# A change to a kernel

A Trainium2 kernel in raw Bass. Each change is traced through the code before it is run; then its result is given, and at the end why.

## The inputs

The reference program's inputs, by name, type and shape:

~~~text
x: float32 [8, 512, 256]
ctx_1024: float32 [8, 1024, 256]
mask_BxSxS2_bk1: bool [8, 512, 1024]
L0_xattn_Wq: float32 [256, 256]
L0_xattn_bq: float32 [256]
L0_xattn_Wk: float32 [256, 256]
L0_xattn_bk: float32 [256]
L0_xattn_Wv: float32 [256, 256]
L0_xattn_bv: float32 [256]
L0_xattn_Wo: float32 [256, 256]
L0_xattn_bo: float32 [256]
L0_ffn_Ws1: float32 [256, 1024]
L0_ffn_bs1: float32 [1024]
L0_ffn_Ws2: float32 [512, 256]
L0_ffn_bs2: float32 [256]
L0_ffn_We1: float32 [12, 256, 1536]
L0_ffn_be1: float32 [12, 1536]
L0_ffn_We2: float32 [12, 768, 256]
L0_ffn_be2: float32 [12, 256]
L0_ffn_Wr: float32 [256, 12]
L0_ffn_br: float32 [12]
~~~

## The kernel

This version passes the check below. Parts that the changes do not touch are left out, as marked.

~~~python
import concourse.bass as bass
from concourse import mybir
from contextlib import ExitStack
FP32, FP16, BF16 = mybir.dt.float32, mybir.dt.float16, mybir.dt.bfloat16
I32, U32, U8 = mybir.dt.int32, mybir.dt.uint32, mybir.dt.uint8
ALU, ACT, AX = mybir.AluOpType, mybir.ActivationFunctionType, mybir.AxisListType
P = 128
B, TQ, TK, D = 8, 512, 1024, 256
H, DH = 16, 16
LEFT = 2
QT = TQ // P
DT = D // P
N = B * TQ
NT = N // P
KC = 256
# ... lines 16 to 25 left out
class Path:
    ONCE = ("cleared", "extras", "began")
    LEFT_OVER = ("scattered", "rows_out", "ratio", "meta_link", "meta")
    ONLY_MASKED = ("mask_loaded", "mask_ready", "negm", "odd_last", "xn2_saved")
    def __init__(self, nc, ctx, name, chunks, buffers, masked, before=None):
# ... lines 31 to 33 left out
        self.per = dict(
            x_loaded=16, ctx_loaded=16 * c, res_loaded=16, mask_loaded=16, mask_ready=1,
            ln1_link=2, ve1=1, rstd1=1, xn_ready=1, xT_mm=2, xT_set=2, q_mm=2, qh=2, ql=2,
# ... lines 37 to 42 left out
            picks_ready=1, rank_mm=1, place_link=5, scattered=16 * 2 * QT, rows_out=1, ratio=1, meta_link=2, meta=2,
            words_loaded=32, summed=QT - 1, odd_link=2,
            odd_last=1, worst=1, began=1, cleared=1, extras=16 * 2 * (buffers + max(buffers, c)))
        if before is None:
            self.passed = ctx.enter_context(nc.semaphore(f"{name}_passed"))
            self.sem = {n: ctx.enter_context(nc.semaphore(f"{name}_{n}")) for n in self.per}
            self.ahead = dict(self.per, scattered=0)
# ... lines 50 to 54 left out
    def start_ahead(self, eng):
        for n, s in self.sem.items():
            if self.ahead[n]:
                eng.sem_inc(s, self.ahead[n])
    def until(self, eng, name, count, alone=False):
        if isinstance(count, int) and count <= 0:
            return
        eng.wait_ge(self.sem[name], count + self.ahead[name])
        if alone and not isinstance(count, int):
# ... lines 64 to 72 stand in the diff
    sem, until, of, sem_per = path.sem, path.until, path.of, path.per
    def sb(name, shape, dt):
        return ctx.enter_context(nc.sbuf_tensor(f"{path.name}_{name}", shape, dt))
    xbuf = sb("xbuf", [P, QT, D], FP32)
    xres = sb("xres", [P, QT, D], FP32)
    xn = sb("xn", [P, QT, D], FP32)
    stats = sb("stats", [P, QT, 6], FP32)
    mv = sb("mv", [P, QT, 2], FP32)
    rstd = sb("rstd", [P, QT], FP32)
    xT = sb("xT", [P, DT, TQ], FP32)
    qh = sb("qh", [P, DT, TQ], FP16)
    ql = sb("ql", [P, DT, TQ], FP16)
    cbuf = sb("cbuf", [P, 2, D], FP32)
    cT = sb("cT", [P, DT, KC], FP32)
    kh = sb("kh", [P, DT, KC], FP16)
    kl = sb("kl", [P, DT, KC], FP16)
    nk = max(NB, C)
    NV = C if general else 3
    Qs = [sb(f"Qs{u}", [P, NPAIR, TQ], FP16) for u in range(NB)]
    Kz = [sb(f"Kz{u}", [P, NPAIR, 2, KC], FP16) for u in range(nk)]
    V = [sb(f"V{u}", [P, 2, H, 32], FP32) for u in range(NV)]
# ... lines 94 to 101 left out
    onT = sb("onT", [P, DT, TQ], FP32)
# ... lines 103 to 105 left out
    x2T = sb("x2T", [P, DT, TQ], FP32)
# ... lines 107 to 130 left out
    psS = [ctx.enter_context(nc.psum_tensor(f"{path.name}_psS{i}", [P, 512], FP32)) for i in range(2)]
    psT = [ctx.enter_context(nc.psum_tensor(f"{path.name}_psT{i}", [P, 512], FP32)) for i in range(2)]
    psV = [ctx.enter_context(nc.psum_tensor(f"{path.name}_psV{i}", [P, 512], FP32)) for i in range(2)]
    psM = [ctx.enter_context(nc.psum_tensor(f"{path.name}_psM{i}", [P, 512], FP32)) for i in range(2)]
# ... lines 135 to 143 left out
    def vs(b, c):
        return V[c if general else b % NV]
    def xn2_of(b):
        return xn2 if general else keep["xn2"][:, b * QT:(b + 1) * QT, :]
    def real(b):
        return 0 <= b < B
    def left_over(b):
        return not general and b >= B - LEFT
# ... lines 152 to 154 left out
    def _(sp):
# ... lines 156 to 160 left out
        def load_ctx(b, i):
            until_sp("cT_mm", of("cT_mm", b, i))
            sp.dma_start(cbuf[:], c_v[b, path.chunks[i]]).then_inc(sem["ctx_loaded"], 16)
        def load_res(b):
            until_sp("acc_done", of("acc_done", b, 0))
            until_sp("xn2_ready", of("xn2_ready", b, 0))
            sp.dma_start(xres[:], x_v[b]).then_inc(sem["res_loaded"], 16)
        def write_q(b):
            until_sp("qs_loaded", of("qs_loaded", b, 0))
            for part, (tile, done) in enumerate(((qh, "qh"), (ql, "ql"))):
                until_sp(done, of(done, b, DT))
                sp.dma_start(qstk[part].rearrange("(o p) q -> p o q", p=P), tile[:]).then_inc(sem["qstk_w"], 16)
        def stack_q(b):
            until_sp("qstk_w", of("qstk_w", b, 32))
            until_sp("st_mm", of("st_mm", b - NB + 1, 0))
            for j in range(2):
                for s, part in enumerate((0, 1, 0)):
                    r = 64 * j + DH * s
                    src = qstk[part].rearrange("(t j r) q -> j r t q", j=2, r=DH)
                    sp.dma_start(qs(b)[r:r + DH, :, :], src[j]).then_inc(sem["qs_loaded"], 16)
                r = 64 * j + 48
                sp.dma_start(qs(b)[r:r + 1, :, :], scratch["zero_row"][:, 0:NPAIR, :]).then_inc(sem["qs_loaded"], 16)
        def write_k(b, i):
            n = sem_per["kz_loaded"] // C
            until_sp("kz_loaded", of("kz_loaded", b, n * i))
            for part, (tile, done) in enumerate(((kh, "kh"), (kl, "kl"))):
                until_sp(done, of(done, b, i + 1))
                sp.dma_start(kstk[part].rearrange("(o p) k -> p o k", p=P), tile[:]).then_inc(sem["kstk_w"], 16)
        def stack_k(b, i):
            until_sp("kstk_w", of("kstk_w", b, 32 * (i + 1)))
            until_sp("st_mm", of("st_mm", b - NB + 1, 0))
            for j in range(2):
                for s, part in enumerate((0, 0, 1)):
                    r = 64 * j + DH * s
                    src = kstk[part].rearrange("(t j r) k -> j r t k", j=2, r=DH)
                    sp.dma_start(kz(b, i)[r:r + DH, :, j, :], src[j]).then_inc(sem["kz_loaded"], 16)
# ... lines 197 to 228 left out
        if general:
            extra_rows()
            until_sp("extras", sem_per["extras"])
            with sp.Fori(0, B) as b:
# ... lines 233 to 235 left out
                for i in range(C):
                    load_ctx(b, i)
                    if i == 0:
                        load_res(b)
                        write_q(b)
                        stack_q(b)
                    write_k(b, i)
                    stack_k(b, i)
                max_rows(b)
                save_xn2(b)
            until_sp("xn2_saved", of("xn2_saved", B, 0))
            return
# ... lines 248 to 268 stand in the diff
        until_sp("extras", sem_per["extras"])
        for b in range(-2, B + 1):
            slot(b)
    @block.tensor
    def _(pe):
        held = [None, None]
        down = dict(b=0, n=0, end=0)
        across = dict(b=0, n=0, end=0, share=0, turn=0)
        def one_score():
            if across["n"] < across["end"]:
                scores(across["b"], across["n"])
                across["n"] += 1
        def one_score_T():
            if down["n"] < down["end"]:
                scores_T(down["b"], down["n"])
                down["n"] += 1
        def step():
            if general:
                return
            one_score_T()
            i = across["turn"]
            across["turn"] = i + 1
            for _ in range(across["share"] * (i + 1) // 4 - across["share"] * i // 4):
                one_score()
        def misc(what, b, reader, k=1):
            bank = MISC[what]
            if held[bank]:
# ... lines 296 to 303 stand in the diff
                mm.then_inc(sem[done], 1)
                step()
        def product(out, left, right):
            for dt in range(DT):
                mm = nc.tensor.matmul(out, left(dt), right(dt), start=(dt == 0), stop=(dt == DT - 1))
# ... lines 309 to 317 stand in the diff
            for dt in range(DT):
                for t in range(2):
                    mm = nc.tensor.transpose(ps[:, dt * KC + t * P:dt * KC + (t + 1) * P],
                                             cbuf[:, t, dt * P:(dt + 1) * P], keep["ident"][:])
            mm.then_inc(sem["cT_mm"], 1)
        def q_proj(b, o):
            until(pe, "xT_set", of("xT_set", b, 2))
            ps = misc(f"Q{o}", b, "ql", o + 1)
            nc.tensor.matmul(ps[:], keep["Wq"][:, 0, o * P:(o + 1) * P], xT[:, 0, :], start=True, stop=False)
            step()
            nc.tensor.matmul(ps[:], keep["Wq"][:, 1, o * P:(o + 1) * P], xT[:, 1, :], start=False, stop=True)\
                .then_inc(sem["q_mm"], 1)
        def k_proj(b, i):
            until(pe, "cT_set", of("cT_set", b, i + 1))
            ps = misc("K", b, "kl", i + 1)
            for o in range(DT):
                if o:
                    step()
                mm = product(ps[:, o * KC:(o + 1) * KC], w_cols("Wk", o * P, P), lambda dt: cT[:, dt, :])
            mm.then_inc(sem["k_mm"], 1)
        def v_proj(b, i):
            ps = misc("V", b, "v_ready", i + 1)
            for t in range(2):
                if t:
                    step()
                mm = product(ps[:, t * D:(t + 1) * D], lambda dt: cT[:, dt, t * P:(t + 1) * P], w_cols("Wv", 0, D))
            mm.then_inc(sem["v_mm"], 1)
# ... lines 345 to 362 left out
        def m_T(b):
            if C == 1:
                until(pe, "max_done", of("max_done", b, 32))
            else:
                until(pe, "negm", of("negm", b, 1))
            ps = misc("mT", b, "mT_ready")
            for t in range(QT):
                mm = nc.tensor.transpose(ps[0:H, t * P:(t + 1) * P], negm[:, t, :], keep["ident"][:])
            mm.then_inc(sem["mT_mm"], 1)
# ... lines 372 to 385 left out
        def weighted(b, k):
            g, kb = k // (2 * C), k % (2 * C)
            until(pe, "exp_done", of("exp_done", b, 4 * k + 4))
            if k == 0:
                until(pe, "v_ready", of("v_ready", b, C))
            if kb == 0:
                until(pe, "oT_ready", of("oT_ready", b, g - 1))
            for i in range(4):
                mm = nc.tensor.matmul(psV[g % 2][32 * i:32 * i + 32, :], vs(b, kb // 2)[:, kb % 2, 4 * g + i, :],
                                      PT[:, (4 * k + i) % NPT, :], start=(kb == 0), stop=(kb == 2 * C - 1),
                                      skip_group_check=True)
            mm.then_inc(sem["pv_mm"], 1)
        def o_X(b, g):
            until(pe, "oT_ready", of("oT_ready", b, g + 1))
            ps = misc(f"oX{g}", b, "on_ready", g + 1)
            for t in range(QT):
                mm = nc.tensor.transpose(ps[:, t * P:(t + 1) * P], oT[:, g % 2, t * P:(t + 1) * P], keep["ident"][:])
            mm.then_inc(sem["oX_mm"], 1)
        def on_T(b):
            until(pe, "on_ready", of("on_ready", b, GROUPS))
            transposes("onT", b, on, "onT_mm", "onT_set")
        def o_proj(b, k):
            until(pe, "onT_set", of("onT_set", b, 2))
            ps = misc(f"O{k}", b, "x1_done", k + 1)
            for j in range(2):
                if j:
                    step()
# ... lines 413 to 415 left out
        def x2_T(b):
            until(pe, "xn2_ready", of("xn2_ready", b, 1))
            transposes("x2T", b, xn2_of(b), "x2T_mm", "x2_set")
        def router(b):
            until(pe, "x2_set", of("x2_set", b, 2))
            ps = misc("R", b, "rt_link")
            for t in range(QT):
                mm = product(ps[:, t * E:(t + 1) * E], lambda dt: x2T[:, dt, t * P:(t + 1) * P], w_cols("Wr", 0, E))
            mm.then_inc(sem["r_mm"], 1)
        def rank(b):
            until(pe, "picks_ready", of("picks_ready", b, 1))
            ps = misc("rank", b, "place_link", 2)
            for t in range(QT + 1):
                for s in range(min(t + 1, QT)):
                    left = keep["below"] if s == t else keep["ones16"]
                    mm = nc.tensor.matmul(ps[:, t * E:(t + 1) * E], left[:], picks[:, s, :], start=(s == 0),
                                          stop=(s == min(t, QT - 1)))
            mm.then_inc(sem["rank_mm"], 1)
# ... lines 434 to 440 stand in the diff
                        q_proj(b, 0)
                        q_proj(b, 1)
                    k_proj(b, i)
                    v_proj(b, i)
                stacks_ready(b)
                for n in range(32 * C):
                    scores(b, n)
                m_T(b)
                for k in range(UNITS):
                    for i in range(4):
                        scores_T(b, 4 * k + i)
                    weighted(b, k)
                    if k % (2 * C) == 2 * C - 1:
                        o_X(b, k // (2 * C))
                on_T(b)
                o_proj(b, 0)
                o_proj(b, 1)
                x2_T(b)
                router(b)
                rank(b)
            return
        def slot(b):
            def begin(k):
# ... lines 464 to 555 stand in the diff
                                 stop=True).then_inc(sem["odd_last"], 1)
        for b in range(-2, B + 2):
            slot(b)
    @block.scalar
    def _(act):
        def copy_T(what, dst, b, dt, done):
            nc.scalar.activation(dst[:, dt, :], psM[MISC[f"{what}{dt}"]][:], ACT.Copy).then_inc(sem[done], 1)
        def set_xT(b, dt):
            until(act, "q_mm", of("q_mm", b, 0))
            until(act, "xT_mm", of("xT_mm", b, dt + 1))
            copy_T("xT", xT, b, dt, "xT_set")
        def set_cT(b, i):
            until(act, "v_mm", of("v_mm", b, i))
            until(act, "cT_mm", of("cT_mm", b, i + 1))
            nc.scalar.activation(cT[:].rearrange("p a k -> p (a k)"), psM[MISC["cT"]][:], ACT.Copy).then_inc(sem["cT_set"], 1)
        def q_high(b, o):
            until(act, "qstk_w", of("qstk_w", b, 0))
            until(act, "q_mm", of("q_mm", b, o + 1))
            nc.scalar.activation(qh[:, o, :], psM[MISC[f"Q{o}"]][:], ACT.Identity, bias=keep["bqk"][:, o:o + 1])\
                .then_inc(sem["qh"], 1)
        def k_high(b, i):
            until(act, "kstk_w", of("kstk_w", b, 32 * i))
            until(act, "k_mm", of("k_mm", b, i + 1))
            for o in range(DT):
                ins = nc.scalar.activation(kh[:, o, :], psM[MISC["K"]][:, o * KC:(o + 1) * KC], ACT.Identity,
                                           bias=keep["bqk"][:, 2 + o:3 + o])
            ins.then_inc(sem["kh"], 1)
        def max_T(b):
            until(act, "m_rows", of("m_rows", b, 0))
            until(act, "mT_mm", of("mT_mm", b, 1))
            nc.scalar.activation(mT16[:], psM[MISC["mT"]][0:H, :], ACT.Copy).then_inc(sem["mT_ready"], 1)
        def exps(b, k, these=range(4)):
            for i in these:
                n = 4 * k + i
                until(act, "st_mm", of("st_mm", b, n + 1))
                if i == 0:
                    until(act, "pv_mm", of("pv_mm", b, k + 1 - NPT // 4))
                nc.scalar.activation(PT[:, n % NPT, :], psT[n % 2][:], ACT.Exp).then_inc(sem["exp_done"], 1)
        def out_T(b, g):
            until(act, "oX_mm", of("oX_mm", b, g - 1))
            until(act, "pv_mm", of("pv_mm", b, 2 * C * (g + 1)))
            nc.scalar.activation(oT[:, g % 2, :], psV[g % 2][:], ACT.Copy).then_inc(sem["oT_ready"], 1)
        def set_onT(b, dt):
            until(act, "o_mm", of("o_mm", b, 0))
            until(act, "onT_mm", of("onT_mm", b, dt + 1))
            copy_T("onT", onT, b, dt, "onT_set")
# ... lines 602 to 610 left out
        if general:
            with act.Fori(0, B) as b:
                for dt in range(DT):
                    set_xT(b, dt)
                for i in range(C):
                    set_cT(b, i)
                    if i == 0:
                        q_high(b, 0)
                        q_high(b, 1)
                    k_high(b, i)
                max_T(b)
                for k in range(UNITS):
                    exps(b, k)
                    if k % (2 * C) == 2 * C - 1:
                        out_T(b, k // (2 * C))
                for dt in range(DT):
                    set_onT(b, dt)
                for dt in range(DT):
                    set_x2T(b, dt)
# ... lines 630 to 689 stand in the diff
    def _(dve):
        ahead = dict(b=None, n=0, left=0)
        def one_maximum():
            if ahead["left"]:
                maximum(ahead["b"], ahead["n"])
                ahead.update(n=ahead["n"] + 1, left=ahead["left"] - 1)
        def moments(b, src, st, mom, link):
            for t in range(QT):
                ins = nc.vector.bn_stats(st[:, t, :], src[:, t, :])
# ... lines 699 to 703 left out
        def normalise(src, mom, rs, dst):
            for t in range(QT):
                ins = nc.vector.tensor_scalar(dst[:, t, 0:D], src[:, t, :], mom[:, t, 0:1], rs[:, t:t + 1],
                                              ALU.subtract, ALU.mult)
            return ins
        def ln1_moments(b):
            until(dve, "x_loaded", of("x_loaded", b, 16), alone=True)
            moments(b, xbuf, stats, mv, "ln1_link")
        def ln1(b):
            until(dve, "rstd1", of("rstd1", b, 1))
            until(dve, "xT_mm", of("xT_mm", b, 0))
            normalise(xbuf, mv, rstd, xn).then_inc(sem["xn_ready"], 1)
        def q_low(b, o):
            until(dve, "qstk_w", of("qstk_w", b, 0))
            until(dve, "qh", of("qh", b, o + 1))
            nc.vector.scalar_tensor_tensor(ql[:, o, :], psM[MISC[f"Q{o}"]][:], keep["bqk"][:, o:o + 1], qh[:, o, :],
                                           ALU.add, ALU.subtract).then_inc(sem["ql"], 1)
        def k_low(b, i):
            until(dve, "kstk_w", of("kstk_w", b, 32 * i))
            until(dve, "kh", of("kh", b, i + 1))
            for o in range(DT):
                ins = nc.vector.scalar_tensor_tensor(kl[:, o, :], psM[MISC["K"]][:, o * KC:(o + 1) * KC],
                                                     keep["bqk"][:, 2 + o:3 + o], kh[:, o, :], ALU.add, ALU.subtract)
            ins.then_inc(sem["kl"], 1)
        def v_bias(b, i):
            until(dve, "pv_mm", of("pv_mm", b - (0 if general else NV - 1), 0))
            until(dve, "v_mm", of("v_mm", b, i + 1))
            for t in range(2):
                ins = nc.vector.tensor_tensor(vs(b, i)[:, t, :, 0:DH],
                                              psM[MISC["V"]][:, t * D:(t + 1) * D].rearrange("p (h r) -> p h r", h=H),
                                              keep["bv"][:].rearrange("p (h r) -> p h r", h=H), ALU.add)
            ins.then_inc(sem["v_ready"], 1)
        def maximum(b, n):
# ... lines 737 to 740 left out
            src = psS[n % 2][:].rearrange("p (j k) -> p j k", j=2)
            if C == 1:
                nc.vector.tensor_reduce(negm[:, t, 2 * p:2 * p + 2], src, AX.X, ALU.max,
                                        negate=True).then_inc(sem["max_done"], 1)
            else:
                nc.vector.tensor_reduce(mx[:, t, 2 * p:2 * p + 2, c], src, AX.X, ALU.max).then_inc(sem["max_done"], 1)
# ... lines 747 to 751 left out
        def normalised_out(b, g):
            k = MISC[f"oX{g}"]
            until(dve, "oX_mm", of("oX_mm", b, g + 1))
            src = psM[k][:].rearrange("p (t i r) -> p t i r", t=QT, i=4)
            until(dve, "on_ready", of("on_ready", b, g))
            nc.vector.reciprocal(rec[:], src[:, :, :, DH]).then_inc(sem["rec"], 1)
            until(dve, "rec", of("rec", b, g + 1))
            if g == 0:
                until(dve, "onT_mm", of("onT_mm", b, 0))
            dst = on[:].rearrange("p t (h r) -> p t h r", h=H)[:, :, 4 * g:4 * g + 4, :]
            nc.vector.tensor_tensor(dst, src[:, :, :, 0:DH], rec[:].unsqueeze(3).to_broadcast([P, QT, 4, DH]),
                                    ALU.mult).then_inc(sem["on_ready"], 1)
        def residual(b, k):
            until(dve, "res_ready", of("res_ready", b, 1))
            until(dve, "o_mm", of("o_mm", b, k + 1))
            dst = xres[:, 2 * k:2 * k + 2, :].rearrange("p t d -> p (t d)")
            nc.vector.tensor_tensor(dst, psM[MISC[f"O{k}"]][:], dst, ALU.add).then_inc(sem["x1_done"], 1)
        def ln2_moments(b):
            until(dve, "x1_done", of("x1_done", b, 2), alone=True)
            moments(b, xres, stats2, mv2, "ln2_link")
        def ln2(b):
            until(dve, "rstd2", of("rstd2", b, 1))
            if general:
                until(dve, "x2T_mm", of("x2T_mm", b, 0))
                until(dve, "xn2_saved", of("xn2_saved", b, 0))
                until(dve, "rows_out", of("rows_out", b, 0))
            normalise(xres, mv2, rstd2, xn2_of(b)).then_inc(sem["xn2_ready"], 1)
        def logits(b):
            until(dve, "r_mm", of("r_mm", b, 1))
# ... lines 781 to 791 stand in the diff
            ins.then_inc(sem["rt_link"], 1)
# ... lines 793 to 798 stand in the diff
                                              keep["iota_e"][:].unsqueeze(1).to_broadcast([P, QT, E]),
                                              keep["topf"][:, bass.ds(b * QT, QT), k:k + 1].to_broadcast([P, QT, E]), ALU.is_equal)
            ins.then_inc(sem["rt_link"], 1)
            until(dve, "rt_link", of("rt_link", b, 5))
            until(dve, "rank_mm", of("rank_mm", b, 0))
            nc.vector.tensor_tensor(picks[:], keep["pick"][:, 0, bass.ds(b * QT, QT), :],
                                    keep["pick"][:, 1, bass.ds(b * QT, QT), :], ALU.add).then_inc(sem["picks_ready"], 1)
        def places(b):
            until(dve, "rank_mm", of("rank_mm", b, 1))
            ranks = psM[MISC["rank"]]
# ... lines 809 to 822 left out
            if left_over(b):
# ... lines 824 to 826 left out
            until(dve, "rows_out", of("rows_out", b, 0))
# ... lines 828 to 842 left out
        if general:
            with dve.Fori(0, B) as b:
# ... lines 845 to 847 left out
                ln1_moments(b)
                ln1(b)
                for i in range(C):
                    if i == 0:
                        q_low(b, 0)
                        q_low(b, 1)
                    k_low(b, i)
                    v_bias(b, i)
# ... lines 856 to 858 left out
                for g in range(GROUPS):
                    normalised_out(b, g)
                residual(b, 0)
                residual(b, 1)
                ln2_moments(b)
                ln2(b)
                logits(b)
                route(b)
                places(b)
            return
        def slot(b):
            def begin(k):
                if real(b + 1):
                    ahead.update(b=b + 1, n=sum(SCORES[:k]), left=SCORES[k])
# ... lines 873 to 936 stand in the diff
    def _(pool):
        def rstd_of(b, mom, link, rs, done, half):
            until(pool, link, of(link, b, 2))
            until(pool, done, of(done, b, 0), alone=True)
            nc.gpsimd.tensor_scalar(rs[:], mom[:, :, 1], EPS, None, ALU.add).then_inc(sem[half], 1)
            until(pool, half, of(half, b, 1))
            nc.gpsimd.tensor_tensor(rs[:], rs[:], keep["minus_half"][:], ALU.pow).then_inc(sem[done], 1)
        def res_bias(b):
# ... lines 945 to 948 left out
        def keep_x1(b):
            until(pool, "x1_done", of("x1_done", b, 2))
            for t in range(QT):
                ins = nc.gpsimd.tensor_tensor(keep["acc"][:, bass.ds(b * QT + t, 1), :].rearrange("p o d -> p (o d)"),
                                              xres[:, t, :], keep["bs2"][:], ALU.add)
            ins.then_inc(sem["acc_done"], 1)
# ... lines 955 to 977 left out
        def rows_out(b):
            until(pool, "scattered", of("scattered", b + 1, 0))
            pool.sem_inc(sem["rows_out"], 1)
        def sum_words(b):
            until(pool, "words_loaded", of("words_loaded", b, 32))
            nc.gpsimd.tensor_tensor(sums[:], words[:, 0, :], words[:, 1, :], ALU.add).then_inc(sem["summed"], 1)
            for t in range(2, QT):
                until(pool, "summed", of("summed", b, t - 1))
                nc.gpsimd.tensor_tensor(sums[:], sums[:], words[:, t, :], ALU.add).then_inc(sem["summed"], 1)
        def rstd1(b):
            rstd_of(b, mv, "ln1_link", rstd, "rstd1", "ve1")
        def rstd2_(b):
            rstd_of(b, mv2, "ln2_link", rstd2, "rstd2", "ve2")
        if general:
            nc.gpsimd.memset(xn2[:, :, D + 4:DX], 0.0)
        else:
            rstd1(0)
# ... lines 995 to 998 left out
        for tile in V:
# ... lines 1000 to 1002 left out
        if general:
            with pool.Fori(0, B) as b:
                rstd1(b)
                res_bias(b)
                rstd2_(b)
                keep_x1(b)
                meta(b)
                scatter(b)
# ... lines 1011 to 1030 stand in the diff
    ctx.close()
def setup(nc, ctx, io, keep, scratch, path_list):
    inner = ExitStack()
    def sb(name, shape, dt):
        return inner.enter_context(nc.sbuf_tensor(f"setup_{name}", shape, dt))
    def sem(name):
        return ctx.enter_context(nc.semaphore(f"setup_{name}"))
    names = ["Wq", "Wk", "Wv", "Wo"]
    raw = [sb(f"raw{w}", [P, DT, D], FP32) for w in names]
# ... lines 1040 to 1093 left out
    def _(pe):
# ... lines 1095 to 1098 left out
        for i in range(4):
            if i >= 2:
                pe.wait_ge(w_set, i - 1)
            for dt in range(DT):
                for o in range(DT):
# ... lines 1104 to 1123 left out
def keep_tensors(nc, ctx):
# ... lines 1125 to 1127 left out
    for w, n in (("Wq", D), ("Wk", D), ("Wv", D), ("Wo", D), ("Wr", E)):
        keep[w] = sb(w, [P, DT, n], FP32)
# ... lines 1130 to 1152 left out
def scratch_tensors(nc):
    def dram(name, shape, dt):
        return nc.dram_tensor(name, shape, dt).ap()
    return dict(qstk=dram("qstk", [2, D, TQ], FP16), kstk=dram("kstk", [2, D, KC], FP16),
# ... lines 1157 to 1166 left out
W1COLS, WCOLS = DT * 2 * HR, DT * 2 * HR + EX_PAIRS * D
# ... lines 1168 to 1171 left out
class Stage:
    def __init__(self, nc, ctx, name, pairs):
        self.pairs = pairs
        self.banks = 4 if pairs % 4 == 0 else 3
        self.per = dict(x_loaded=16, xT_mm=1, xh=1, xl=1, h_mm=pairs, gelu=pairs, act=pairs, acth=pairs,
                        actl=pairs, y_mm=1, y_ready=1, meta_loaded=16, w_link=1, w_set=1, t_link=2, t_set=1, y_scaled=1, added=16 * NBT, row_done=1)
        self.ahead = dict(self.per, added=0)
# ... lines 1179 to 1185 left out
def feed_forward(nc, io, keep, scratch, shared, expert):
# ... lines 1187 to 1222 left out
    raw_s1 = st[1][:, 0:DT * 2 * HS].rearrange("p (t f) -> p t f", t=DT)
    raw_s2 = st[1][:, DT * 2 * HS:DT * 2 * HS + SH_PAIRS * D].rearrange("p (t d) -> p t d", t=SH_PAIRS)
    s1 = [sb(f"s1{x}", [P, DT, 2 * HS], FP16) for x in "hl"]
# ... lines 1226 to 1229 left out
    w1 = [[part[:, 0:W1COLS].rearrange("p (t f) -> p t f", t=DT) for part in wx[u]] for u in range(2)]
# ... lines 1231 to 1235 left out
    xh = sb("xh", [P, DT, NB], FP16)
    xl = sb("xl", [P, DT, NB], FP16)
# ... lines 1238 to 1275 left out
    def experts(eng, before, body, piece=None):
        eng.wait_ge(table_ready, 1)
        def one(half, u, n, at, last):
# ... lines 1279 to 1281 left out
            def own(t, beside=None):
                with eng.If(t < n):
                    body(e, u, nc.s_assert_within(at + t, 0, NBLK - 1, skip_runtime_bounds_check_because=
                                               "t < n, and an expert's last block is within all experts' blocks"), beside)
            lead = 0
            if piece and (not last or u == 0):
                lead = PIECES // EX_PAIRS
                with eng.Fori(0, lead) as t:
                    def beside(j):
                        piece(e + 1, half + (1 + u), 1 - u, at, t * EX_PAIRS + j, j == 0)
                    own(t, beside)
                    with eng.If(t >= n):
                        for j in range(EX_PAIRS):
                            beside(j)
# ... lines 1296 to 1313 left out
    shared_parts = [(s1[0][:, dt, :], s1[1][:, dt, :], raw_s1[:, dt, :]) for dt in range(DT)]
# ... lines 1315 to 1317 left out
    def _(sp):
# ... lines 1319 to 1322 left out
        def load_shared(m):
            until(shared, "xT_mm", of(shared, "xT_mm", m))
# ... lines 1325 to 1351 left out
        def load_rows(n):
            until(expert, "xT_mm", of(expert, "xT_mm", n))
# ... lines 1354 to 1362 left out
        experts(sp, None, lambda e, u, n, beside: load_rows(n + 1))
# ... lines 1364 to 1366 left out
    def _(pool):
# ... lines 1368 to 1396 left out
        def load_weights(e, u):
            pool.dma_start(st[u][:, 0:W1COLS].rearrange("p (t f) -> p t f", t=DT),
# ... lines 1399 to 1412 left out
        def add_rows(e, u, n, beside):
# ... lines 1414 to 1432 left out
    def _(pe):
# ... lines 1434 to 1437 left out
        def row_transposes(stage, m):
            stage.until(pe, "x_loaded", of(stage, "x_loaded", m, 16))
            stage.until(pe, "xl", of(stage, "xl", m))
            for dt in range(DT):
# ... lines 1442 to 1444 left out
            mm.then_inc(stage.sem["xT_mm"], 1)
        def ffn(stage, m, wa, wb, more):
            n = stage.pairs
            stage.until(pe, "xl", of(stage, "xl", m, 1))
            for j in range(n):
                stage.until(pe, "act", of(stage, "act", m, j + 1 - stage.banks))
                for half in range(2):
                    lo = (half * n + j) * P
                    terms = [(wa[0], xh), (wa[0], xl), (wa[1], xh)]
                    for dt in range(DT):
                        for i, (a, x) in enumerate(terms):
                            mm = nc.tensor.matmul(psH[j % stage.banks][:, half * NB:(half + 1) * NB], a[:, dt, lo:lo + P],
                                                  x[:, dt, :], start=(dt == 0 and i == 0), stop=(dt == DT - 1 and i == 2))
# ... lines 1458 to 1494 left out
        experts(pe, weights_ready, lambda e, u, n, beside: ffn(expert, n, w1[u], w2[u], True))
    @block.scalar
    def _(act):
        act.wait_ge(s_loaded, 32)
        for hi, lo, src in shared_parts:
            nc.scalar.activation(hi, src, ACT.Copy).then_inc(s_high, 1)
# ... lines 1501 to 1507 left out
        def row_high(stage, m):
            stage.until(act, "xT_mm", of(stage, "xT_mm", m, 1))
            nc.scalar.activation(xh[:].rearrange("p t n -> p (t n)"), psX[:], ACT.Copy).then_inc(stage.sem["xh"], 1)
        def ffn(stage, m, gate_bias, more, beside=None):
# ... lines 1512 to 1517 left out
            for j in range(n):
# ... lines 1519 to 1524 left out
                if beside:
                    beside(j)
# ... lines 1527 to 1532 left out
        def high_piece(e, use, u, done, k, begins):
            if begins:
# ... lines 1535 to 1537 left out
                if done is not None:
                    expert.until(act, "y_mm", done, alone=True)
# ... lines 1540 to 1553 left out
        def expert_rows(e, u, n, beside):
            ffn(expert, n, b1g, True, beside)
# ... lines 1556 to 1563 left out
    def _(dve):
# ... lines 1565 to 1570 left out
        for i, (hi, lo, src) in enumerate(shared_parts):
            dve.wait_ge(s_high, i + 1)
            nc.vector.tensor_tensor(lo, src, hi, ALU.subtract).then_inc(s_low, 1)
# ... lines 1574 to 1620 left out
        def ffn(stage, m, bias, more, result, beside=None):
# ... lines 1622 to 1628 left out
            for j in range(n):
# ... lines 1630 to 1635 left out
                if beside:
                    beside(j)
# ... lines 1638 to 1648 left out
        def low_piece(e, use, u, done, k, begins):
# ... lines 1650 to 1678 left out
        def expert_block(e, u, n, beside):
            def with_weights(j):
                row_weights(n, j)
                if beside:
                    beside(j)
# ... lines 1684 to 1699 left out
def xattn_moe(nc, io):
    ctx = ExitStack()
    with ctx:
# ... lines 1703 to 1708 left out
        odd = nc.values_load(keep["odd_i"][0:1, 0:1], min_val=0, max_val=P)
        with nc.If(odd > 0):
            attention(nc, whole, io, keep, scratch)
        feed_forward(nc, io, keep, scratch, shared, expert)
_INS = dict(x="x", ctx="ctx_1024", mask="mask_BxSxS2_bk1", Wq="L0_xattn_Wq", bq="L0_xattn_bq", Wk="L0_xattn_Wk",
# ... lines 1714 to 1731 left out
~~~

## The check

Each version is built for the chip and then run in the instruction-level simulator with its race detector on. The run must end, and the outputs must be finite and agree with the reference within bounds. A version can fail by a data race, a semaphore race, a deadlock, NaN or inf, wrong values, a read of memory that it has not written, or a refusal by the build. The simulator fills memory that was never written with NaN and refuses most reads of bytes that still belong to an earlier tile.

## Change 1, to the kernel above

~~~diff
--- before.py
+++ after.py
@@ -64,9 +64,9 @@
             eng.sem_inc(self.passed, 1)
     def of(self, name, b, k):
         return b * self.per[name] + k
-MISC = dict(x2T0=0, x2T1=1, R=0, oX3=1, cT=0, xT0=1, xT1=0, K=1, rank=0, onT0=1, onT1=0, oX0=1, O0=0, O1=1, oX1=0,
-            mT=1, Q0=0, Q1=1, V=0, oX2=1, odd=0)
-SCORES = (0, 4, 7, 6, 7, 6, 2, 0)
+MISC = dict(V=0, oX3=1, cT=0, xT0=0, xT1=0, K=1, onT0=0, onT1=0, x2T0=0, x2T1=0, R=1, oX0=0, Q0=1, Q1=0, rank=1, oX1=0,
+            O0=1, mT=0, O1=1, oX2=0, odd=0)
+SCORES = (0, 5, 6, 6, 5, 6, 4, 0)
 def attention(nc, path, io, keep, scratch):
     ctx = ExitStack()
     C, NB, general = path.nc_, path.buffers, path.masked
@@ -248,21 +248,20 @@
         def slot(b):
             if real(b + 1):
                 stack_k(b + 1, 0)
-            if real(b - 1):
-                load_res(b - 1)
-            if real(b + 1):
                 stack_q(b + 1)
             if real(b + 3):
                 load_x(b + 3)
-                load_ctx(b + 3, 0)
             if real(b + 1):
                 load_words(b + 1)
+            if real(b + 3):
+                load_ctx(b + 3, 0)
+            if real(b - 1):
+                load_res(b - 1)
             if real(b + 2):
                 write_k(b + 2, 0)
+                write_q(b + 2)
             if real(b + 1):
                 max_rows(b + 1)
-            if real(b + 2):
-                write_q(b + 2)
         load_x(0)
         load_ctx(0, 0)
         extra_rows()
@@ -296,8 +295,8 @@
                 until(pe, *held[bank])
             held[bank] = (reader, of(reader, b, k))
             return psM[bank]
-        def transposes(what, b, src, done, reader):
-            for dt in range(DT):
+        def transposes(what, b, src, done, reader, these=range(DT)):
+            for dt in these:
                 ps = misc(f"{what}{dt}", b, reader, dt + 1)
                 for t in range(QT):
                     mm = nc.tensor.transpose(ps[:, t * P:(t + 1) * P], src[:, t, dt * P:(dt + 1) * P], keep["ident"][:])
@@ -309,9 +308,9 @@
             return mm
         def w_cols(w, lo, n):
             return lambda dt: keep[w][:, dt, lo:lo + n]
-        def x_T(b):
+        def x_T(b, dt):
             until(pe, "xn_ready", of("xn_ready", b, 1))
-            transposes("xT", b, xn, "xT_mm", "xT_set")
+            transposes("xT", b, xn, "xT_mm", "xT_set", [dt])
         def c_T(b, i):
             until(pe, "ctx_loaded", of("ctx_loaded", b, 16 * (i + 1)))
             ps = misc("cT", b, "cT_set", i + 1)
@@ -434,7 +433,8 @@
         if general:
             with pe.Fori(0, B) as b:
                 held[:] = [("x2_set", of("x2_set", b - 1, 2)), ("place_link", of("place_link", b - 1, 2))]
-                x_T(b)
+                x_T(b, 0)
+                x_T(b, 1)
                 for i in range(C):
                     c_T(b, i)
                     if i == 0:
@@ -464,92 +464,93 @@
                 if real(b + 1):
                     if k == 1:
                         stacks_ready(b + 1)
-                    across.update(b=b + 1, n=sum(SCORES[:k]), end=sum(SCORES[:k + 1]), share=SCORES[k], turn=0)
+                        across.update(b=b + 1, n=0, end=0)
+                    while across["n"] < across["end"]:
+                        one_score()
+                    across.update(end=sum(SCORES[:k + 1]), share=SCORES[k], turn=0)
                 if real(b):
-                    down.update(b=b, n=4 * k, end=4 * k + 4)
-            def rest():
-                while down["n"] < down["end"] or across["n"] < across["end"]:
-                    one_score_T()
-                    one_score()
+                    if k == 0:
+                        down.update(b=b, n=0)
+                    down.update(end=4 * k + 4)
+            def weigh(k):
+                if real(b):
+                    while down["n"] < 4 * k + 4:
+                        one_score_T()
+                    weighted(b, k)
             begin(0)
-            if real(b - 2):
-                x2_T(b - 2)
+            if real(b + 1):
+                v_proj(b + 1, 0)
             if real(b - 1):
                 weighted(b - 1, 7)
             step()
-            if real(b - 2):
-                router(b - 2)
-            rest()
-            begin(1)
             if real(b - 1):
                 o_X(b - 1, 3)
             step()
-            if real(b):
-                weighted(b, 0)
+            begin(1)
+            step()
             if real(b + 2):
                 c_T(b + 2, 0)
-                step()
-                x_T(b + 2)
-            rest()
+            step()
+            if real(b + 2):
+                x_T(b + 2, 0)
+            weigh(0)
+            if real(b + 2):
+                x_T(b + 2, 1)
             begin(2)
-            if real(b):
-                weighted(b, 1)
-            step()
             if real(b + 2):
                 k_proj(b + 2, 0)
             step()
+            weigh(1)
+            if real(b - 1):
+                on_T(b - 1)
+            begin(3)
+            if real(b - 2):
+                x2_T(b - 2)
+            weigh(2)
+            if real(b - 2):
+                router(b - 2)
+            step()
+            if real(b):
+                o_X(b, 0)
+            step()
+            begin(4)
+            if real(b + 2):
+                q_proj(b + 2, 0)
+            step()
+            weigh(3)
+            if real(b + 2):
+                q_proj(b + 2, 1)
+            step()
+            begin(5)
             if real(b - 2):
                 rank(b - 2)
-            rest()
-            begin(3)
-            if real(b - 1):
-                on_T(b - 1)
+            step()
             if real(b):
-                weighted(b, 2)
-                step()
-                o_X(b, 0)
-            rest()
-            begin(4)
+                o_X(b, 1)
             step()
+            weigh(4)
+            step()
+            step()
+            begin(6)
             if real(b - 1):
                 o_proj(b - 1, 0)
             step()
-            if real(b):
-                weighted(b, 3)
-            rest()
-            begin(5)
+            weigh(5)
+            while across["n"] < across["end"]:
+                one_score()
+            if real(b + 1):
+                m_T(b + 1)
+            step()
+            step()
+            begin(7)
             if real(b - 1):
                 o_proj(b - 1, 1)
             step()
+            weigh(6)
             if real(b):
-                weighted(b, 4)
-                step()
-                o_X(b, 1)
-            rest()
-            begin(6)
-            while across["n"] < across["end"]:
+                o_X(b, 2)
+            while down["n"] < down["end"]:
                 one_score_T()
-                one_score()
-            if real(b + 2):
-                q_proj(b + 2, 0)
-            if real(b + 1):
-                m_T(b + 1)
-            step()
-            if real(b):
-                weighted(b, 5)
-            if real(b + 2):
-                q_proj(b + 2, 1)
-            rest()
-            begin(7)
-            step()
-            if real(b + 2):
-                v_proj(b + 2, 0)
-            step()
-            if real(b):
-                weighted(b, 6)
-                step()
-                o_X(b, 2)
-            rest()
             if b == B - 1:
                 until(pe, "odd_last", 2)
                 nc.tensor.matmul(misc("odd", 0, "odd_last", 4)[0:1, 0:1], odd_row[:], keep["ones32"][:], start=True,
@@ -630,60 +631,56 @@
                 ratio(b)
             return
         def slot(b):
-            def exp(k, *these):
+            def exp(*these):
                 if real(b):
-                    exps(b, k, these)
+                    for n in these:
+                        exps(b, n // 4, [n % 4])
+            if real(b - 1):
+                out_T(b - 1, 3)
+            exp(0, 1)
+            if real(b + 2):
+                set_cT(b + 2, 0)
+            exp(2)
+            if real(b + 2):
+                set_xT(b + 2, 0)
+            exp(3, 4)
+            if real(b + 2):
+                set_xT(b + 2, 1)
+            exp(5, 6)
+            if real(b + 2):
+                k_high(b + 2, 0)
+            exp(7)
+            if real(b - 1):
+                set_onT(b - 1, 0)
+            if real(b):
+                out_T(b, 0)
+            exp(8)
+            if real(b - 1):
+                set_onT(b - 1, 1)
+            exp(9)
             if real(b - 2):
                 set_x2T(b - 2, 0)
-            exp(0, 0)
+            exp(10)
             if real(b - 2):
                 set_x2T(b - 2, 1)
-            exp(0, 1)
-            if real(b - 1):
-                out_T(b - 1, 3)
-            exp(0, 2, 3)
-            exp(1, 0)
+            exp(11, 12, 13, 14)
             if real(b + 2):
-                set_cT(b + 2, 0)
-            exp(1, 1)
+                q_high(b + 2, 0)
+            exp(15)
+            if real(b):
+                out_T(b, 1)
+            exp(16, 17)
             if real(b + 2):
-                set_xT(b + 2, 0)
-            exp(1, 2)
-            if real(b + 2):
-                set_xT(b + 2, 1)
-            exp(1, 3)
-            exp(2, 0, 1)
-            if real(b):
-                out_T(b, 0)
-            if real(b + 2):
-                k_high(b + 2, 0)
-            exp(2, 2, 3)
-            if real(b - 1):
-                set_onT(b - 1, 0)
-            exp(3, 0)
-            if real(b - 1):
-                set_onT(b - 1, 1)
-            exp(3, 1)
+                q_high(b + 2, 1)
+            exp(18, 19)
             if real(b - 2) and not left_over(b - 2):
                 ratio(b - 2)
-            exp(3, 2, 3)
-            exp(4, 0, 1, 2)
+            exp(20, 21, 22, 23)
             if real(b):
-                out_T(b, 1)
-            exp(4, 3)
-            exp(5, 0, 1, 2, 3)
-            exp(6, 0, 1)
-            if real(b + 2):
-                q_high(b + 2, 0)
+                out_T(b, 2)
             if real(b + 1):
                 max_T(b + 1)
-            exp(6, 2)
-            if real(b):
-                out_T(b, 2)
-            exp(6, 3)
-            if real(b + 2):
-                q_high(b + 2, 1)
-            exp(7, 0, 1, 2, 3)
+            exp(24, 25, 26, 27, 28, 29, 30, 31)
         for b in range(-2, B + 2):
             slot(b)
     @block.vector
@@ -781,11 +778,13 @@
             until(dve, "rt_link", of("rt_link", b, 0))
             nc.vector.tensor_tensor(lg[:], psM[MISC["R"]][:, 0:QT * E].rearrange("p (t e) -> p t e", t=QT),
                                     keep["br"][:].unsqueeze(1).to_broadcast([P, QT, E]), ALU.add).then_inc(sem["rt_link"], 1)
-        def route(b):
+        def route(b, beside=None):
             until(dve, "rt_link", of("rt_link", b, 1), alone=True)
             for t in range(QT):
                 ins = nc.vector.max(top[:, t, :], lg[:, t, :])
             ins.then_inc(sem["rt_link"], 1)
+            if beside:
+                beside()
             until(dve, "rt_link", of("rt_link", b, 2), alone=True)
             for t in range(QT):
                 ins = nc.vector.max_index(topi[:, t, :], top[:, t, :], lg[:, t, :])
@@ -793,6 +792,8 @@
             until(dve, "rt_link", of("rt_link", b, 3))
             nc.vector.tensor_copy(keep["topf"][:, bass.ds(b * QT, QT), :], topi[:, :, 0:2]).then_inc(sem["rt_link"], 1)
             nc.vector.tensor_tensor(keep["gap"][:, bass.ds(b * QT, QT)], top[:, :, 1], top[:, :, 0], ALU.subtract)
+            if beside:
+                beside()
             until(dve, "rt_link", of("rt_link", b, 4))
             for k in range(2):
                 ins = nc.vector.tensor_tensor(keep["pick"][:, k, bass.ds(b * QT, QT), :],
@@ -873,64 +874,64 @@
             def rest():
                 while ahead["left"]:
                     one_maximum()
-            if real(b + 2):
-                ln1_moments(b + 2)
+            if real(b - 2):
+                residual(b - 2, 1)
+                ln2_moments(b - 2)
+            if real(b + 1):
+                v_bias(b + 1, 0)
             if b == 0:
                 until(dve, "cleared", 1)
             if real(b):
                 odd_keys(b)
-            if real(b + 2):
-                ln1(b + 2)
             begin(1)
-            if real(b - 2):
-                logits(b - 2)
             if real(b - 1):
                 normalised_out(b - 1, 3)
-            one_maximum()
             if real(b - 2):
-                route(b - 2)
+                ln2(b - 2)
             rest()
             begin(2)
             rest()
+            if real(b + 3):
+                ln1_moments(b + 3)
+            begin(3)
             if real(b + 2):
                 k_low(b + 2, 0)
-            begin(3)
+            rest()
+            begin(4)
+            if real(b - 2):
+                logits(b - 2)
+            if real(b):
+                normalised_out(b, 0)
+            if real(b - 2):
+                route(b - 2, one_maximum)
+            rest()
+            begin(5)
+            if real(b + 2):
+                q_low(b + 2, 0)
+            one_maximum()
+            if real(b + 2):
+                q_low(b + 2, 1)
+            rest()
             if real(b - 2):
                 places(b - 2)
+            begin(6)
+            if real(b):
+                normalised_out(b, 1)
             rest()
-            begin(4)
-            if real(b):
-                normalised_out(b, 0)
-            rest()
-            begin(5)
-            one_maximum()
             if real(b - 1):
                 residual(b - 1, 0)
-            rest()
-            begin(6)
-            rest()
-            if real(b - 1):
-                residual(b - 1, 1)
-            if real(b):
-                normalised_out(b, 1)
-            if real(b + 2):
-                q_low(b + 2, 0)
-            if real(b - 1):
-                ln2_moments(b - 1)
-            if real(b + 2):
-                q_low(b + 2, 1)
-            if real(b - 1):
-                ln2(b - 1)
-            if real(b + 2):
-                v_bias(b + 2, 0)
             if real(b):
                 normalised_out(b, 2)
+            if real(b + 3):
+                ln1(b + 3)
             if b == B - 1:
                 nc.vector.tensor_reduce(most[:], worst[:], AX.X, ALU.max).then_inc(sem["odd_last"], 1)
                 until(dve, "odd_last", 1)
                 nc.vector.tensor_scalar(odd_row[:], most[:], 0.0, None, ALU.not_equal).then_inc(sem["odd_last"], 1)
                 until(dve, "odd_last", 3)
                 nc.vector.tensor_copy(keep["odd_i"][:], psM[MISC["odd"]][0:1, 0:1]).then_inc(sem["odd_last"], 1)
+        ln1_moments(0)
+        ln1(0)
         for b in range(-2, B + 2):
             slot(b)
     @block.gpsimd
@@ -1011,20 +1012,20 @@
                 rows_out(b)
             return
         def slot(b):
-            if real(b + 2) and b > -2:
-                rstd1(b + 2)
+            if real(b - 2):
+                rstd2_(b - 2)
+                keep_x1(b - 2)
+            if real(b - 3) and not left_over(b - 3):
+                rows_out(b - 3)
+            if real(b + 3):
+                rstd1(b + 3)
             if real(b - 1):
                 res_bias(b - 1)
+            if real(b + 1):
+                sum_words(b + 1)
             if real(b - 2) and not left_over(b - 2):
                 meta(b - 2)
                 scatter(b - 2)
-            if real(b - 1):
-                rstd2_(b - 1)
-                keep_x1(b - 1)
-            if real(b - 2) and not left_over(b - 2):
-                rows_out(b - 2)
-            if real(b + 1):
-                sum_words(b + 1)
         for b in range(-2, B + 2):
             slot(b)
     nc.disable_value_cache = False
~~~

### Trace

1. Diff, in order.
 - MISC and SCORES: a new bank map (0 or 1 of psM for each product); the shares are 0,5,6,6,5,6,4,0, sum 32.
 - SP slot: new order stack_k, stack_q, load_x, load_words, load_ctx, load_res, write_k, write_q, max_rows.
 - PE: `transposes` takes `these`; x_T is per dt; the slot is rewritten with `weigh`, and v_proj moves to slot b for batch b+1.
 - ACT: the slot is reordered.
 - DVE: `route` takes `beside`; ln1 goes to b+3, v_bias to b+1, and residual 1/ln2 to b-2.
 - Pool: rstd2_ and keep_x1 for b-2 come first, rows_out is for b-3, and rstd1 is for b+3.

2. MISC hazards. `misc` waits `until(pe, *held[bank])`, the last reader of that bank, before each new use, so outside the general loop (which presets `held`) a write after read is ordered for any map. The question is whether each recorded reader is the final one. Q0 records ql count 1, and q_low waits qh, so both readers are covered. K uses kl, R uses rt_link count 1 (logits is the first rt_link increment), and rank uses place_link 2. mT uses mT_ready. These counts do not depend on the map.

3. PE bank sequence in a middle slot b:
 V(b+1)=0, oX3(b-1)=1, cT(b+2)=0, xT0=0, xT1=0, K=1, onT0(b-1)=0, onT1=0, x2T0(b-2)=0, x2T1=0, R=1, oX0(b)=0, Q0(b+2)=1, Q1=0, rank(b-2)=1, oX1(b)=0, O0(b-1)=1, mT(b+1)=0, O1(b-1)=1, oX2(b)=0.
 The printed MISC agrees. Bank 1's last user is O1(b-1), whose reader is x1_done count 2, made by residual(b-1,1). That opens DVE slot b+1 (`residual(b - 2, 1)`), ahead of normalised_out(b,3), so PE's oX3 in slot b+1 waits on something earlier on DVE. Bank 0's last user is oX2, whose reader is normalised_out(b,2), in DVE slot b. V(b+2) follows it.

4. Does ACT's order match PE's? The ACT list: out_T(b-1,3), exp 0,1, set_cT, exp 2, set_xT0, exp 3,4, set_xT1, exp 5,6, k_high, exp 7, set_onT0, out_T(b,0), exp 8, set_onT1, exp 9, set_x2T0, exp 10, set_x2T1, exp 11-14, q_high0, exp 15, out_T(b,1).
 - The score guard for psT's two banks is in the left-out scores_T; two banks imply that score n needs exp n-2.
 - begin(0) gives down end=4, and the steps issue scores 0 and 1 (after weighted 7 and after o_X 3), then 2 after begin(1) and 3 after c_T. Before c_T PE has issued 0,1,2; score 2 needs exp 0, which precedes set_cT. Score 3 needs exp 1, also before. After c_T, xT0 needs cT_set (held bank 0), and set_cT follows exp 1. No cycle.
 - xT0 is issued before weigh(0), which needs exp 3. set_xT0 sits after exp 2 (score 2 issued) and before exp 3 (score 3 issued).
 - In weigh(0), weighted(b,0) needs exp 3 and v_ready(b). xT1 then waits xT_set 1. ACT has exp 4 before set_xT1.

5. Exp 4 precedes set_xT1, so score 4 must come without needing set_xT1. begin(1) set end to 8, and the steps are: one after begin(1) (score 2), one after c_T (score 3). `transposes` ends each dt with `step()`, so x_T(b+2,0) issues score 4 and x_T(b+2,1) issues score 5. Does product c_T contain a step? Its printed body has none.
 Score 4 comes after xT0's transposes and needs exp 2, which precedes set_xT0. Score 5 needs exp 3.
 The trail then: begin(2); k_proj one inner step (o=1), score 6; step, score 7; weigh(1) needs exp 7. k_proj's inner step is between K's matmuls, and score 6 needs exp 4. k_high follows exp 6 and precedes exp 7; K is complete by then. k_proj needs cT_set, earlier.
 One correction: begin(0) caps end at 4 and weighted(b-1,7) comes first, so any step in v_proj (t=1) issues score 0. Thus scores 0 (v_proj), 1, 2 (after o_X), then 3 after begin(1), 4 after c_T, 5 after xT0, weigh(0), 6 after xT1, 7 in k_proj, and the step issues score 8 (end=12 after begin(2)).

6. Recheck with that run. Score 2, before begin(1), needs exp 0, whose ACT predecessor is out_T(b-1,3). That needs weighted(b-1,7), already issued. But o_X(b-1,3) waits oT_ready, supplied by it. Score 3 needs exp 1. Score 4, after c_T, needs exp 2; before exp 2 stands set_cT, which needs cT_mm from c_T, issued, and v_mm(b+2, i=0), i.e. v_proj(b+1), issued at slot start. Score 5, after xT0, needs exp 3, behind set_xT0: issued. set_xT0 also waits q_mm of b+1, done in slot b-1. xT1 needs exp 4's successor? It waits xT_set 1, before exp 4. Score 6 needs exp 4: score 4 issued. Score 7 in k_proj needs exp 5, behind set_xT1: issued. Score 8 needs exp 6. weigh(1) needs exp 7, behind k_high: issued, and kh's kstk_w wait concerns batch b+1's write_k, in SP slot b-1.

7. on_T(b-1) follows weigh(1). onT0 waits bank 0's holder xT_set 2 and on_ready(b-1) 4, which normalised_out(b-1,3) gives at DVE slot b's start. Step: score 9, needing exp 7. set_onT0 then out_T(b,0), needing weighted(b,1) and oX_mm(b,-1), i.e. batch b-1's four: done. onT1 waits set_onT0; step: score 10, needing exp 8. ACT has exp 8 before set_onT1: score 8 issued. x2T0 waits set_onT1; step: score 11, needing exp 9: issued. x2T1 waits set_x2T0, behind exp 9; step has end 16: score 12, needing exp 10, behind set_x2T0: fine. weigh(2) needs exp 11, behind set_x2T1: issued. The o_mm guard on set_onT asks for O products of b-2: finished in slot b-1.

8. Later ACT entries. Router's step gives 13, o_X(b,0)'s 14; exp 12 has no foreign gate. q_proj 0 gives 15 and 16 inner and outer. Score 16 needs exp 14. q_high0 stands after 14: Q0 issued. weigh(3) needs exp 15, behind q_high0. q_high's qstk_w wait is for batch b+1, written in SP slot b-1. Score 17 in q_proj 1 needs exp 15; score 18 needs exp 16, behind out_T(b,1), which needs weighted(b,3): issued by weigh(3), and oX_mm(b,0) counted 0 more, o_X(b,0): issued. q_high1 follows exp 17. Then exp 18, 19 wait only on scores; `ratio` needs scatter metadata from DVE/Pool. weigh(4), exp 19, is ahead of ratio.

9. Does `ratio(b-2)` block a cycle? Its inputs (left out) derive from route. DVE before it: k_low, normalised_out(b,0), scores maxima. Maxima for begin(4) rely on PE shares up to SCORES[3]..[4].

10. DVE against PE shares. begin(k) on DVE offers sum(SCORES[:k]) to SCORES[k] maxima, and PE's begin(k+1) finishes share k. normalised_out(b,0) in DVE group 4 comes after group 3's 6 maxima; PE finishes those at begin(4), after o_X(b,0). PE before begin(4) waits on router's bank 1, kl (k_low, ahead of group 3's rest on DVE), and x2_T's xn2_ready (ln2, group 1). Psum banks psS allow PE only two scores ahead: PE's begin(3) flush needs group-2 maxima, done before k_low; k_proj itself needs only oX3's on_ready. Group 4: q_proj 0 waits bank 1's rt_link 1 (logits) before score share 4 ends; logits precedes all group-4 maxima, fine. q_proj 1 needs on_ready 1, before route. The first share-4 scores then wait only on group-3 maxima.

11. Group 5: PE begin(5) flushes share 4; rank needs ql 1 (bank 1), and picks_ready. DVE: q_low0, one maximum, q_low1. o_X(b,1) needs ql 2 through bank 0. PE's step before o_X may issue only a share-5 score. q_low1 comes after one maximum, n=22, which needs share-5 score 0. PE: rank, step (turn 0: 6*1//4=1), then o_X. Score 22 issued, maximum runs, q_low1 frees bank 0. Closed by `share * (i + 1) // 4`. places follows group-5 rest; O0 waits place_link 2, in PE group 6, after begin(6) flushed. normalised_out(b,1) follows places; m_T needs max_done 32, group 6 rest. O1 waits x1_done 1, residual 0: after group 6. oX2 waits mT_ready.

12. Cross-slot Pool question: places(b-2) waits rows_out(b,0), i.e. rows_out of b-3, now Pool slot b after keep_x1(b-2). Pool earlier needs ln2_moments(b-2), DVE slot start. rows_out(b-3) needs its scatter, Pool slot b-1. rstd1(b+3) needs ln1_moments(b+3), DVE group 2; res_bias(b-1) needs res_loaded, with load_res(b-1) needing acc_done for b-2, keep_x1(b-2): Pool slot b, earlier. xn2_ready(b-2) comes from DVE group 1. SP's stack_k/stack_q(b+1) wait st_mm(b-NB+2,0).

13. xbuf reuse: load_x(b+3) overwrites batch b+2's xbuf. ln1(b+2) ran in slot b-1; the load_x guard is left out, presumably on xn_ready, and load_x(b+3) now precedes ln1_moments(b+3). At start, ln1_moments(0) and ln1(0) run before slot -2, whose ln1 is b=1, and `rstd1(0)` is emitted by Pool before its loop. SP issues load_x(0) first, then slot -2 loads x(1). ln1(1) waits xT_mm for batch 0 (PE slot -2): supplied. Slot 5 ends at real(8)=no; every batch 0..7 appears once.

14. Ends: residual(7,1) falls in slot 9, the last; rstd2_(7) and keep_x1(7) in Pool slot 9; x2_T(7), router, rank in PE slot 9. Batch 7 is left over, as is 6, so ratio and scatter are skipped. The b==B-1 check: odd holds bank 0 after oX2(7), which normalised_out(7,2) freed before the DVE tail; worst's maxima are from odd_keys. V(b+1) at slot -1 uses v_proj(0), cT from slot -2; set_cT(1) waits v_mm(0). v_bias(b+1) waits pv_mm for batch b-1 complete (NV=3: b+1-2, count 0, i.e. through batch b-2): satisfied early.

15. PE's weighted(b-1,7) needs exp 31 of b-1, after PE's flush of `down`. v_proj(b+1)'s step calls one_score_T(b) 0, psT bank 0, needing exp 30 of b-1: ACT's tail supplies it. PT reuse is guarded by pv_mm in exps. xn2 in `keep` per batch avoids reuse; xres is loaded after acc_done and xn2_ready.

16. No fault follows from the printed lines. The riskiest arrangement is q_low1 behind one maximum, closed by PE's step before o_X(b,1); the residual risk is a hang through a left-out guard. The forecast is a pass.

Verdict before the run: it passes the check (chance of passing: 73 in 100).

### Result

The version passed the check.

## Why change 1 passed

A near version deadlocked:

~~~text
DeadlockException: Deadlock detected!
simulate(): machine quiescent with 27 timeline(s) still parked — deadlock:
  Core 0: PE waits for DVE, DVE waits for PE.
  The program has branches, so an instruction said to be still to come may never run.
  Core 0: PE is stuck at I-2941 (Matmult, kernel.py:556): fast_x1_done (Sem144) is 15 and must be >= 16. DVE I-5325 (TensorTensor, kernel.py:765) would add 1, but comes 2 instructions after I-5322, where DVE is stuck; 4 more instructions would add to it.
[cut]
~~~

From that version to this one:

~~~diff
--- before.py
+++ after.py
@@ -66,5 +66,5 @@
         return b * self.per[name] + k
 MISC = dict(V=0, oX3=1, cT=0, xT0=0, xT1=0, K=1, onT0=0, onT1=0, x2T0=0, x2T1=0, R=1, oX0=0, Q0=1, Q1=0, rank=1, oX1=0,
-            O0=1, mT=0, O1=1, oX2=0, odd=1)
+            O0=1, mT=0, O1=1, oX2=0, odd=0)
 SCORES = (0, 5, 6, 6, 5, 6, 4, 0)
 def attention(nc, path, io, keep, scratch):
~~~

The tail of slot 7 is the fragile place. There DVE runs `until(dve, "odd_last", 3)`, and PE's `misc("odd", 0, "odd_last", 4)` matmul must come first. `misc` waits for the last reader of the bank that `MISC` names, so the bank decides what PE waits for.

With `odd=0`, bank 0's last holder is `o_X(7, 2)`. Its reader `normalised_out(b, 2)` stands in DVE slot 7 above the tail, so the wait can be met.

With `odd=1`, the only line that differs, bank 1's last holder is `o_proj(6, 1)`, whose reader is `residual(6, 1)`. This change moved that to the head of DVE slot 8 (`residual(b - 2, 1)`), behind the tail. PE waits for DVE, and DVE waits for PE.

The message fits: `fast_x1_done` must reach 16, which is 2 started ahead + 6×2 + 2 (taking 2 per batch; that entry is left out). At 15, `residual(6, 0)` is counted and `residual(6, 1)` is not. The message names PE's wait and the later DVE TensorTensor; that DVE is parked at the tail's `odd_last` wait is likely, from the code.

The rule, from the code: a bank's last reader must precede, on its engine, any wait for the product that reuses the bank.

On a chip. No chip run of this version is shown, and a pass in the simulator leaves that open.

The trace in hindsight. The forecast was right. Step 14 decided it: "odd holds bank 0 after oX2(7), which normalised_out(7,2) freed before the DVE tail". Step 16 ranked q_low1 riskiest instead.

Step 7, "batch b-1's four: done": `of("oX_mm", b, -1)` asks for the first three. Step 8, "oX_mm(b,0) counted 0 more, o_X(b,0)": that count is met by batch b-1's products, without o_X(b,0). Step 10, "needs only oX3's on_ready": `k_proj` also waits `cT_set`. Step 14, "pv_mm for batch b-1 complete": the count is through b-2, as its own bracket says. Step 4's count of scores before c_T was corrected in step 5. Step 5, "weighted(b-1,7) comes first": the new slot issues `v_proj(b + 1, 0)` before `weighted(b - 1, 7)`; the run of scores listed there is still right.

Steps 4, 9, 13 and 14 (odd_keys) lean on left-out lines. The pass settles step 16's doubt about a hang in this run.

To carry over. When a PSUM bank map is changed and readers move to a later slot, find the last holder of the bank used by a one-off product at the tail, and check that its reader comes before the reading engine's wait for that product.
